# A change to a kernel

A Trainium2 kernel in raw Bass. Each change is traced through the code before it is run; then its result is given, and at the end why.

## The inputs

From the reference program:

~~~python
kernel_name = 'mk_decoder_preln_d1_seqx_r4_1e4f9d'
~~~

The reference program's inputs, by name, type and shape:

~~~text
x: float32 [2, 512, 1024]
ctx_4096: float32 [2, 1024, 1024]
L0_attn_q_codes: int32 [1024, 4096]
L0_attn_q_scales: float32 [8, 4096]
L0_attn_k_codes: int32 [1024, 1024]
L0_attn_k_scales: float32 [8, 1024]
L0_attn_v_codes: int32 [1024, 1024]
L0_attn_v_scales: float32 [8, 1024]
L0_attn_o_codes: int32 [4096, 1024]
L0_attn_o_scales: float32 [32, 1024]
L0_xattn_x1_scale: float32 [1]
L0_xattn_x1_zp: float32 [1]
L0_xattn_x2_scale: float32 [1]
L0_xattn_x2_zp: float32 [1]
L0_ffn_weight: float32 [1024, 1024]
~~~

## The kernel

This version passes the check below. Parts that the changes do not touch are left out, as marked.

~~~python
from contextlib import ExitStack
import numpy as np
import concourse.bass as bass
from concourse import mybir
ALU = mybir.AluOpType
ACT = mybir.ActivationFunctionType
AX_X = mybir.AxisListType.X
F32 = mybir.dt.float32
F16 = mybir.dt.float16
BF16 = mybir.dt.bfloat16
I32 = mybir.dt.int32
P = 128
B, S, D = 2, 512, 1024
NH, NKV, HD, GS = 32, 8, 128, 128
RF = NH // NKV
TT = B * S // P
TB = S // P
KB = D // P
CTX = 1024
NB = D // S
EPS = 1e-5
LN_AT_ONCE = 4
CODE_ZERO = 8.0
SOFT_SCALE = float(HD) ** -0.5
MASKED = -1e30
QMAX = 255.0
Q_MID = 128.0
ROUND = 1.5 * 2.0 ** 23
H_UP = 2.0 ** 10
W_UP = 2.0 ** 12
# ... lines 31 to 33 left out
PIECE = 512
CHUNK = 8 * PIECE
KV_CHUNKS = 4
KV_TILES = 8 * KV_CHUNKS
ROPE_KV = KV_TILES // 2
FIRST_PIECES = 8 * (KV_CHUNKS + 1)
N_PIECES = 8 * (KV_CHUNKS + 2 * NKV)
SLOTS = B * RF
N_SLOTS = NKV * SLOTS
# ... lines 43 to 52 left out
def slot_pieces(i, first, last):
    out, at = [], 0
    for s in range(SLOTS):
        for what in SLOT_PIECES.get(s, []):
            if what[0] == "Q" and s >= RF and last:
                continue
            if s == i and not (what[0] == "Q" and s < RF and first):
                out.append((at, what))
            at += 1
    return out
def piece_at(what, last=False):
    return next(at for s in range(SLOTS) for at, w in slot_pieces(s, False, last) if w == what)
# ... lines 65 to 69 left out
         + [("piece", m) for m in range(2, 6)] + [("roots", TB), ("tile", 0)]
# ... lines 71 to 74 left out
SCORE_AT = {3: 0, 2: 512, 0: 896, 1: 1024}
SCORE_COL = {3: 0, 2: 1, 0: 2, 1: 3}
PROB_UNITS = [[(0, 0)], [(1, 0), (3, 384)], [(2, 0)]]
PROB_AT = {0: 0, 1: 512, 3: 896, 2: 1024}
# ... lines 79 to 85 stand in the diff
        def psum(name):
            return ctx.enter_context(nc.psum_tensor(name, [P, 2, 512], F32))
        def sem(name):
            return ctx.enter_context(nc.semaphore(name))
        x_acc = sb("x_acc", [P, TT, D], F32)
        hT = sb("hT", [P, 2, KB, TT * P], F16)
        k_sb = sb("k_sb", [P, NKV, 2, B * S], F16)
        v_sb = sb("v_sb", [P, NKV, 2, TT, HD], F16)
        w_a = sb("w_a", [P, 2, CHUNK], F16)
# ... lines 95 to 98 left out
        q_sb = sb("q_sb", [P, 2, S], F16)
        rot = sb("rot", [P, S], F32)
        swapped = sb("swapped", [P, S], F32)
        cos_t = sb("cos_t", [P, S], F32)
# ... lines 103 to 108 stand in the diff
        stats = sb("stats", [P, LN_AT_ONCE, NB, 6], F32)
        mean_var = sb("mean_var", [P, LN_AT_ONCE, 2], F32)
        root = sb("root", [P, 4, LN_AT_ONCE], F32)
        neg_max = sb("neg_max", [P, 4], F32)
        row_sum = sb("row_sum", [P, 4], F32)
        row_inv = sb("row_inv", [P, 4], F32)
        scal = sb("scal", [P, 10], F32)
        ones_b = sb("ones_b", [P, P], BF16)
        ctx_raw = sb("ctx_raw", [P, S], F32)
# ... lines 118 to 122 left out
                    v_sb[:, :, :, :, :].rearrange("p h l t d -> p h l (t d)").bitcast(BF16)]
        hT32 = words(hT[:, :, :, :], "p l k t -> p (l k t)", 8)
        wf_raw, wf_sign = [hT32[:, r, :] for r in (0, 1, 5)], [hT32[:, r, :] for r in (2, 6)]
# ... lines 126 to 131 stand in the diff
        h3 = [stage_c[:, :, :].bitcast(F32).rearrange("p r n -> p (r n)"),
              stage_s[:, :, :].rearrange("p r n -> p (r n)")]
        h3_T = w_b[:, :, :].rearrange("p l n -> p (l n)").rearrange("p (r l k t) -> p r l k t", r=4, l=2, k=KB)
        bw_place = [(k_sb[:, 4:7, :, :], 0), (i2_place[1].bitcast(F16)[:, 4:7, :, :], 3),
                    (wa32[:, 0:2, :].bitcast(F16).rearrange("p r (l n) -> p r l n", l=2), 6)]
        def bw_T(k0, k1, l):
            place, first = bw_place[k0 // 3]
# ... lines 139 to 142 left out
        proj_ps, score_ps, probT_ps, out_ps = psum("proj_ps"), psum("score_ps"), psum("probT_ps"), psum("out_ps")
# ... lines 144 to 146 left out
        stage_landed = [sem(f"stage_landed{r}") for r in range(2)]
        piece_scaled = sem("piece_scaled")
        piece_hi = sem("piece_hi")
        piece_done = sem("piece_done")
        own = sem("own")
        own_act = sem("own_act")
        var_ready = sem("var_ready")
        root_ready = sem("root_ready")
        norm_ready = sem("norm_ready")
# ... lines 156 to 161 stand in the diff
        sin_done = sem("sin_done")
        rope_summed = sem("rope_summed")
        rope_hi = sem("rope_hi")
# ... lines 165 to 168 left out
        exp_done = sem("exp_done")
        inv_ready = sem("inv_ready")
# ... lines 171 to 177 left out
        o_done = sem("o_done")
# ... lines 179 to 181 left out
        ctx_landed = sem("ctx_landed")
        ctx_scaled = sem("ctx_scaled")
        ctx_shifted = sem("ctx_shifted")
        ctx_ready = sem("ctx_ready")
# ... lines 186 to 213 left out
        ctx_rows = ctx_in.rearrange("b (k p) d -> (b k) p d", p=P)
        wf_rows = ffn_w.rearrange("(k p) d -> k p d", p=P)
        def piece_region(what):
            kind, a, b = what
# ... lines 218 to 223 stand in the diff
            body(0)
            with eng.Fori(1, CTX_GROUPS + 1) as g:
                body(g, True)
# ... lines 227 to 229 left out
        def ctx_half(g, i):
            q = (g - 1) * SLOTS + i
            dst = i2_place[i // 4][:, bass.ds(g - 1, 1), (i // 2) % 2, (i % 2) * S:(i % 2 + 1) * S]
# ... lines 233 to 235 left out
        def _(sp):
            def load_piece(n, r):
                sp.dma_start(stage_c[:, r, :], codes[bass.ds(n, 1), :, :].rearrange("a p n -> (a p) n"))\
                    .then_inc(stage_landed[r], 16)
                sp.dma_start(stage_s[:, r, :],
                             scales[bass.ds(n, 1), :].broadcast_to([P, PIECE])).then_inc(stage_landed[r], 16)
            for t in range(TB):
                sp.dma_start(x_acc[:, t, :], x_rows[t]).then_inc(x_landed[t], 16)
            load_piece(0, 0)
            load_piece(1, 1)
            for t in range(TB, TT):
                sp.dma_start(x_acc[:, t, :], x_rows[t]).then_inc(x_landed[t], 16)
            with sp.Fori(1, N_PIECES // 2) as m:
# ... lines 249 to 255 stand in the diff
                sp.dma_start(wf_raw[t % 3], wf_rows[t]).then_inc(wf_landed[t % 3], 16)
            for t in range(TT):
                sp.wait_ge(y_ready, 2 * t + 2)
                sp.dma_start(out_rows[t], x_acc[:, t, :]).then_inc(out_stored, 16)
            sp.wait_ge(out_stored, 16 * TT)
        @block.tensor
        def _(pe):
# ... lines 263 to 266 left out
            def proj_tile(n, r, w_at, stat_is_weight, tok, swait):
                w, col = w_at
                if not (isinstance(n, int) and n < 2):
                    pe.wait_ge(proj_swapped, n - 1)
                    pe.wait_ge(proj_read, n - 1)
                pe.wait_ge(*swait)
                for kb in range(KB):
                    if stat_is_weight:
                        stat = lambda l: w[:, l, col + kb * P:col + (kb + 1) * P]
                        mov = lambda l: hT[:, l, kb, tok:tok + S]
                    else:
                        stat = lambda l: hT[:, l, kb, tok:tok + P]
                        mov = lambda l: w[:, l, col + kb * PIECE:col + (kb + 1) * PIECE]
                    last = three_products(proj_ps[:, r, :], stat, mov, kb == 0, kb == KB - 1)
                last.then_inc(proj_done, 1)
            def turn_h(t):
# ... lines 283 to 285 left out
                for u in range(2):
                    for k in range(4):
                        mm = pe.transpose(h_banks[t % 3][:, u, k * P:(k + 1) * P],
                                          hn[:, t % 4, (4 * u + k) * P:(4 * u + k + 1) * P], ident[:, :])
                    mm.then_inc(h_turned, 1)
# ... lines 291 to 301 left out
            pe.wait_ge(h_ready, 2 * TB)
            for n in range(TB):
                kv_tile(n)
                if n == 2:
                    for t in range(TB, TT - 1):
                        turn_h(t)
            turn_h(TT - 1)
# ... lines 309 to 322 stand in the diff
                    pe.wait_ge(proj_ready, p + (ROPE_KV + 1))
                if not (isinstance(p, int) and 3 * p + u < 2):
                    pe.wait_ge(exp_done, p * 3 + (u - 1))
                for qb, off in SCORE_UNITS[u]:
# ... lines 327 to 334 left out
                    mm = pe.matmul(o, q[1], k[0], start=False, stop=True)
                mm.then_inc(s_done, 1)
            def turn(p, i, u):
# ... lines 338 to 342 left out
                for kb, off in PROB_UNITS[u]:
                    for qb in range(kb, TB):
                        mm = pe.transpose(probT_ps[:, r, off + (qb - kb) * P:off + (qb - kb + 1) * P],
                                          prob[:, SCORE_AT[qb] + kb * P:SCORE_AT[qb] + (kb + 1) * P], ident[:, :])
                mm.then_inc(t_done, 1)
            def weigh(p, i, g, r):
# ... lines 349 to 351 left out
                for kb, l, m in order + [(0, 1, 0)]:
                    w = (TB - kb) * P
                    mm = pe.matmul(out_ps[:, r, kb * P:S],
                                   v_sb[:, bass.ds(g, 1), l, b * TB + kb, :].rearrange("p a d -> p (a d)"),
# ... lines 356 to 376 stand in the diff
                small = isinstance(p, int)
                if use == 0 and not (small and p < 2):
                    pe.wait_ge(ao_ready, min(p - 1, N_SLOTS) if small else p - 1)
                if use == 1 and not (small and p <= O_LAG):
                    pe.wait_ge(o_added, p * 2 + (-2 * O_LAG))
                if use == 2:
                    pe.wait_ge(o_added, p * 2 + (1 - 2 * O_LAG))
            def slot(g, i, after_o=lambda k: None):
                p = g * SLOTS + i
                known = isinstance(p, int)
                prev = (g, i - 1) if i else (g - 1, SLOTS - 1)
                nxt = (g, i + 1) if i < SLOTS - 1 else (g + 1, 0)
                has_prev = not (known and (p == 0 or p > N_SLOTS))
# ... lines 390 to 424 stand in the diff
                            pe.wait_ge(cc_ready, h + 1)
                        for k in range(KB):
                            mm = pe.matmul(proj_ps[:, h, :], ones_b[:, :], i2_tile(b * KB + k)[:, h * S:(h + 1) * S],
                                           start=(k == 0), stop=(k == KB - 1))
                        mm.then_inc(col_summed, 1)
            def turn_weights(t):
                pe.wait_ge(wf_ready, t + 1)
                banks = (score_ps, proj_ps)[t % 2]
                if t == 1:
                    pe.wait_ge(cc_ready, B * NB)
                if t >= 2:
                    pe.wait_ge(wf_split, 2 * t - 2)
                for u in range(2):
                    for k in range(4):
                        mm = pe.transpose(banks[:, u, k * P:(k + 1) * P],
                                          wf_out[:, t % 2, (4 * u + k) * P:(4 * u + k + 1) * P], ident[:, :])
                    mm.then_inc(wf_turned, 1)
            def turn_i1(t):
# ... lines 443 to 446 left out
                for k in range(KB):
                    mm = pe.transpose(i1_ps[:, k * P:(k + 1) * P], i1[:, t % 2, k * P:(k + 1) * P], ident_b[:, :])
                mm.then_inc(i1_turned, 1)
            def cross(t):
                b = t // TB
                pe.wait_ge(i1T_ready, t + 1)
                if t == 0:
                    pe.wait_ge(wf_split, 2 * KB)
                for h in range(NB):
                    if t >= 1:
                        pe.wait_ge(x2_ready, 2 * t - 1 + h)
                    for k in range(KB):
                        mm = pe.matmul(score_ps[:, h, :], i1_T[:, t % 2, k, :],
                                       i2_tile(b * KB + k)[:, h * S:(h + 1) * S],
                                       start=(k == 0), stop=(k == KB - 1))
                    mm.then_inc(xat_done, 1)
            def turn_h3(t):
                pe.wait_ge(h3_ready, t + 1)
                for u in range(2):
                    if t == 0:
                        pe.wait_ge(o_added, 2 * N_SLOTS)
                    else:
                        pe.wait_ge(h3_split, 2 * t - 1 + u)
                    for k in range(4):
                        mm = pe.transpose(out_ps[:, u, k * P:(k + 1) * P],
                                          h3[t % 2][:, (4 * u + k) * P:(4 * u + k + 1) * P], ident[:, :])
                    mm.then_inc(h3_turned, 1)
            def dense(t):
                pe.wait_ge(h3_split, 2 * t + 2)
                for h in range(NB):
                    if t >= 1:
                        pe.wait_ge(y_ready, 2 * t - 1 + h)
                    for k in range(KB):
# ... lines 480 to 486 stand in the diff
            each_group(pe, body)
            for i in range(O_LAG):
                if i == O_LAG - 1:
# ... lines 490 to 500 left out
        def _(act):
            act.dma_start(ident[:, :], ident_in).then_inc(const_landed, 16)
            act.dma_start(swapped[:, 0:P], mask_in).then_inc(const_landed, 16)
            act.dma_start(cos_t[:, :], rope_cos).then_inc(const_landed, 16)
            act.dma_start(sin_t[:, :], rope_sin).then_inc(const_landed, 16)
            act.dma_start(scal[:, 0:4], q_scalars.broadcast_to([P, 4])).then_inc(scal_landed, 16)
# ... lines 507 to 511 left out
            def piece(n, r, region, free=None):
                w, col = region
                act.wait_ge(piece_scaled, n + 1)
                if free is not None:
# ... lines 516 to 527 stand in the diff
                    act.wait_ge(*free)
                act.activation(dst, rot[:, :], ACT.Copy).then_inc(rope_hi, 1)
            def h_part(t):
# ... lines 531 to 535 left out
            def kv_piece(m):
                c, j = divmod(m, 8)
                piece(m, m % 2, ((w_a, w_b)[c % 2], j * PIECE), (proj_done, 8 * (c - 1)) if c >= 2 else None)
            def kv_part(n):
# ... lines 540 to 546 stand in the diff
                    act.activation(v_sb[:, (c - 2) * RF:(c - 1) * RF, 0, j, :],
                                   proj_ps[:, n % 2, :].rearrange("p (h d) -> p h d", h=RF), ACT.Copy,
                                   scale=1.0 / (H_UP * W_UP)).then_inc(proj_swapped, 1)
            for what, n in START:
                if what == "roots":
                    next_roots(TB)
                else:
# ... lines 554 to 564 stand in the diff
                r = (3 * i + u) % 2
                act.wait_ge(t_done, p * 3 + (u + 1))
                if u == 0 and not (isinstance(p, int) and p == 0):
                    act.wait_ge(pv_done, p)
                act.activation(probT[:, 0, UNIT_AT[u]:UNIT_AT[u] + UNIT_W[u]], probT_ps[:, r, 0:UNIT_W[u]],
                               ACT.Copy, scale=P_UP).then_inc(probT_hi, 1)
            def exps(p, i, u):
# ... lines 572 to 575 left out
                for qb, off in SCORE_UNITS[u]:
                    w, c = (qb + 1) * P, SCORE_COL[qb]
                    ins = act.activation(prob[:, SCORE_AT[qb]:SCORE_AT[qb] + w], score_ps[:, r, off:off + w], ACT.Exp,
# ... lines 579 to 596 stand in the diff
                pi = (i - 1) % SLOTS
                first, last = first_and_last(g)
                has_prev = not (known and (p == 0 or p > N_SLOTS))
                has_scores = not (known and p >= N_SLOTS)
                has_next = not (known and p >= N_SLOTS - 1)
                if with_ctx:
                    q, _ = ctx_half(g, i)
# ... lines 604 to 628 stand in the diff
                    pb = pi // RF
                    act.wait_ge(pv_done, p)
                    if not (known and p - 1 < SLOTS):
# ... lines 632 to 641 stand in the diff
                    slot(g, i, with_ctx)
            def weight_sums(t):
                act.wait_ge(wf_landed[t % 3], 16 * (t // 3 + 1))
# ... lines 645 to 669 left out
            def i1_T_part(t):
                act.wait_ge(i1_turned, t + 1)
                act.activation(i1_T[:, t % 2, :, :].rearrange("p k t -> p (k t)"),
                               probT_ps[:, 0, :].bitcast(BF16), ACT.Copy).then_inc(i1T_ready, 1)
# ... lines 674 to 704 left out
        def _(pool):
            def sine(n_rope, n):
                pool.wait_ge(proj_swapped, n + 1)
                pool.tensor_tensor(swapped[:, :], swapped[:, :], sin_t[:, :], ALU.mult).then_inc(sin_done, 1)
            def norm(qb):
                at, w, col = SCORE_AT[qb], (qb + 1) * P, SCORE_COL[qb]
                return pool.tensor_tensor(prob[:, at:at + w], prob[:, at:at + w],
                                          row_inv[:, col:col + 1].broadcast_to([P, w]), ALU.mult)
# ... lines 713 to 722 stand in the diff
                    if not (isinstance(p, int) and p >= N_SLOTS - 1):
                        sine(p + 17, p + (KV_TILES + 1))
                    pool.wait_ge(inv_ready, p * 2 + 2)
                    norm(1).then_inc(norm_done, 1)
            each_group(pool, body)
            for t in range(KB + 1):
# ... lines 729 to 732 left out
                if t >= 1:
                    pool.wait_ge(wf_diff, t)
                    pool.tensor_tensor(wf_out[:, (t - 1) % 2, :], wf_out[:, (t - 1) % 2, :], wf_raw[(t - 1) % 3],
                                       ALU.add).then_inc(wf_ready, 1)
        @block.vector
        def _(dve):
# ... lines 739 to 748 left out
            def row_roots(k, last):
# ... lines 750 to 753 left out
                dve.tensor_scalar(root[:, 0, 0:k], mean_var[:, 0:k, 1], EPS, None, ALU.add).then_inc(var_ready, 1)
# ... lines 755 to 758 left out
                then_own(dve.tensor_tensor(root[:, 3, 0:k], root[:, 3, 0:k], root[:, 2, 0:k], ALU.mult))
                then_own(dve.tensor_scalar(root[:, 3, 0:k], root[:, 3, 0:k], -0.5, 1.5, ALU.mult, ALU.add))
                then_own(dve.tensor_tensor(root[:, 3, 0:k], root[:, 3, 0:k], root[:, 2, 0:k], ALU.mult))
# ... lines 762 to 767 stand in the diff
                                         ALU.add, ALU.mult).then_inc(piece_scaled, 1)
            def piece_lo(n, r, region):
                w, col = region
# ... lines 771 to 781 stand in the diff
                dve.tensor_tensor(rot[:, :], rot[:, :], swapped[:, :], ALU.add).then_inc(rope_summed, 1)
# ... lines 783 to 788 stand in the diff
                for m in ms:
                    piece_lo(m, m % 2, ((w_a, w_b)[m // 8 % 2], m % 8 * PIECE))
            def kv_part(n):
# ... lines 792 to 798 stand in the diff
                    dve.wait_ge(proj_swapped, n + 1)
                    dve.scalar_tensor_tensor(
                        v_sb[:, (c - 2) * RF:(c - 1) * RF, 1, j, :],
                        proj_ps[:, n % 2, :].rearrange("p (h d) -> p h d", h=RF), 1.0 / (H_UP * W_UP),
                        v_sb[:, (c - 2) * RF:(c - 1) * RF, 0, j, :], ALU.mult, ALU.subtract)\
                        .then_inc(proj_read, 1)
            def h_stats(first):
                for c in range(TB):
                    dve.wait_ge(x_landed[first + c], 16)
                    ins = row_stats(c, first + c)
                row_roots(TB, ins)
            def h_norm(t):
                if t >= TB:
                    dve.wait_ge(h_turned, 2 * (t - TB) + 2)
                normalise(hn[:, t % TB, :], t, t % TB).then_inc(norm_ready, 1)
            def h_split(t):
                for u in range(2):
                    dve.wait_ge(h_hi, 2 * t + u + 1)
                    dve.scalar_tensor_tensor(hT[:, 1, 4 * u:4 * u + 4, t * P:(t + 1) * P],
                                             h_banks[t % 3][:, u, :].rearrange("p (k t) -> p k t", k=4), H_UP,
                                             hT[:, 0, 4 * u:4 * u + 4, t * P:(t + 1) * P],
                                             ALU.mult, ALU.subtract).then_inc(h_ready, 1)
# ... lines 821 to 835 left out
            dve.tensor_scalar(scal[:, 7:8], scal[:, 3:4], -1.0, Q_MID, ALU.mult, ALU.add)
            dve.tensor_scalar(scal[:, 8:9], scal[:, 3:4], -float(CTX), Q_MID * CTX, ALU.mult, ALU.add)
            dve.tensor_tensor(scal[:, 9:10], scal[:, 0:1], scal[:, 2:3], ALU.mult)
# ... lines 839 to 849 stand in the diff
                rope_lo(p + 16, q_sb[:, 0, :], q_sb[:, 1, :])
            def probT_lo(p, i, u):
                at, w = UNIT_AT[u], UNIT_W[u]
                dve.wait_ge(probT_hi, p * 3 + (u + 1))
                dve.scalar_tensor_tensor(probT[:, 1, at:at + w], probT_ps[:, (3 * i + u) % 2, 0:w], P_UP,
                                         probT[:, 0, at:at + w], ALU.mult, ALU.subtract).then_inc(probT_ready, 1)
            def maxima(p, i, units):
                cols = []
                for u in units:
                    dve.wait_ge(s_done, p * 3 + (u + 1))
                    for qb, off in SCORE_UNITS[u]:
                        c = SCORE_COL[qb]
                        cols.append(c)
                        ins = dve.tensor_reduce(neg_max[:, c:c + 1], score_ps[:, (3 * i + u) % 2, off:off + (qb + 1) * P],
                                                AX_X, ALU.max)
                ins.then_inc(max_raw, 1)
                dve.wait_ge(max_raw, p * 2 + (1 if 0 in units else 2))
                lo, hi = min(cols), max(cols) + 1
                dve.tensor_scalar(neg_max[:, lo:hi], neg_max[:, lo:hi], -SOFT_SCALE, None, ALU.mult)\
                    .then_inc(max_ready, 1)
            def o_add(p, i, k):
                t = (2 * (i - O_LAG) + k) % 16
                tb, nh = TB * (t // 8) + t % 4, (t // 4) % 2
                dve.wait_ge(o_done, p * 2 + (k + 1 - 2 * O_LAG))
                xs = x_acc[:, tb, nh * S:(nh + 1) * S]
                dve.scalar_tensor_tensor(xs, out_ps[:, (3 * i + 2 * k) % 2, :], 1.0 / (O_UP * W_UP), xs,
                                         ALU.mult, ALU.add).then_inc(o_added, 1)
            def slot(g, i, after_o=lambda k: None, with_ctx=False):
                p = g * SLOTS + i
                known = isinstance(p, int)
                pi = (i - 1) % SLOTS
                first, last = first_and_last(g)
                has_prev = not (known and (p == 0 or p > N_SLOTS))
# ... lines 883 to 943 stand in the diff
                for i in range(SLOTS):
                    slot(g, i, with_ctx=with_ctx)
            def weight_diff(t):
                col = t % 2
# ... lines 948 to 952 left out
                dve.scalar_tensor_tensor(wf_out[:, col, :], wf_sign[col], sums[:, 2 + col:3 + col], wf_raw[t % 3],
                                         ALU.mult, ALU.subtract).then_inc(wf_diff, 1)
# ... lines 955 to 965 left out
            def column_part():
                for b in range(B):
                    for h in range(NB):
                        dve.wait_ge(col_summed, b * NB + h + 1)
                        dve.tensor_scalar(cc[:, b, h * S:(h + 1) * S], proj_ps[:, h, :], scal[:, 8:9], scal[:, 6:7],
                                          ALU.add, ALU.mult).then_inc(cc_ready, 1)
# ... lines 972 to 1019 left out
            for t in range(TT):
# ... lines 1021 to 1023 left out
                last = row_stats(0, t)
                if more:
                    last = row_stats(1, t + 2)
# ... lines 1027 to 1039 left out
def _pairs_apart(w):
    r, n = w.shape
    return w.reshape(r, n // HD, HD // 2, 2).transpose(0, 1, 3, 2).reshape(r, n)
def _stream(q, k, v, o, rows):
    q, k = _pairs_apart(q), _pairs_apart(k)
    def heads(w, h, half):
        t = w[:, h * HD:(h + 1) * HD].reshape(KB, rows, HD)[half * 4:half * 4 + 4]
        return t.transpose(1, 0, 2).reshape(rows, PIECE)
    pieces = []
# ... lines 1049 to 1070 left out
def kernel(**inputs):
# ... lines 1072 to 1076 left out
    cos, sin = _rope_tables()
    rows, cols = np.arange(P)[:, None], np.arange(P)[None, :]
    arrays = {
        "x": a["x"],
# ... lines 1081 to 1086 stand in the diff
        "rope_cos": cos,
        "rope_sin": sin,
        "ident": (rows == cols).astype(np.float32),
        "mask": np.where(cols > rows, np.float32(MASKED), np.float32(0.0)),
# ... lines 1091 to 1099 left out
~~~

## The check

Each version is built for the chip and then run in the instruction-level simulator with its race detector on. The run must end, and the outputs must be finite and agree with the reference within bounds. A version can fail by a data race, a semaphore race, a deadlock, NaN or inf, wrong values, a read of memory that it has not written, or a refusal by the build. The simulator fills memory that was never written with NaN and refuses most reads of bytes that still belong to an earlier tile.

## Change 1, to the kernel above

~~~diff
--- before.py
+++ after.py
@@ -79,7 +79,9 @@
 PROB_W = 1280
 UNIT_AT = [0, 512, 1024]
 UNIT_W = [512, 512, 256]
-def build(nc, x_in, ctx_in, codes, scales, q_scalars, ffn_w, rope_cos, rope_sin, ident_in, mask_in, out):
+BY_ACT = (0, 2, 4)
+BY_DVE = (1, 3, 5, 6, 7)
+def build(nc, x_in, ctx_in, codes, scales, q_scales, q_scalars, ffn_w, rope_cos, rope_sin, ident_in, mask_in, out):
     with ExitStack() as ctx:
         def sb(name, shape, dt):
             return ctx.enter_context(nc.sbuf_tensor(name, shape, dt))
@@ -103,6 +105,7 @@
         sin_t = sb("sin_t", [P, S], F32)
         stage_c = sb("stage_c", [P, 2, PIECE], I32)
         stage_s = sb("stage_s", [P, 2, PIECE], F32)
+        q_scale_now = sb("q_scale_now", [P, 2, KB], F32)
         ident = sb("ident", [P, P], F32)
         ident_b = sb("ident_b", [P, P], BF16)
         mask_b = sb("mask_b", [P, P], BF16)
@@ -126,6 +129,9 @@
         wf_out, xn = hT32[:, 3:5, :], [prob[:, 0:D], hT32[:, 6, :]]
         i1 = hT32[:, 7, :].bitcast(BF16).rearrange("p (r n) -> p r n", r=2)
         wa32 = words(w_a[:, :, :], "p l n -> p (l n)", 4)
+        q_acc, q_part = wa32[:, 2, 0:S], [wa32[:, 2, S:2 * S], wa32[:, 3, 0:S]]
+        q_scale_flat = wa32[:, 3, S:S + NH * KB]
+        q_scale = q_scale_flat.rearrange("p (g n) -> p g n", g=NKV)
         cc = wa32[:, 2:4, :]
         i1_T = probT[:, :, :].rearrange("p l n -> p (l n)")[:, 0:2 * D].bitcast(BF16).rearrange(
             "p (r k t) -> p r k t", r=2, k=KB)
@@ -156,6 +162,12 @@
         h_turned = sem("h_turned")
         h_hi = sem("h_hi")
         h_ready = sem("h_ready")
+        q_scale_landed = sem("q_scale_landed")
+        q_scale_ready = sem("q_scale_ready")
+        q_done = sem("q_done")
+        q_taken = sem("q_taken")
+        q_summed = sem("q_summed")
+        q_added = sem("q_added")
         proj_done = sem("proj_done")
         proj_swapped = sem("proj_swapped")
         proj_read = sem("proj_read")
@@ -218,6 +230,10 @@
             return (w_a, (2 * a + b) * PIECE) if kind == "Q" else (w_b, (TB * a + b) * PIECE)
         def body_base(g):
             return g * PER_BODY + BODY_BASE
+        def cut_index(g, what):
+            return g * (TB * NB) + (8 * KV_CHUNKS + TB * what[1] + what[2])
+        def q_free(g, i, what):
+            return (g if i >= RF else g - 1) * (SLOTS * KB) + (RF + what[1] + 1) * KB
         def first_and_last(g):
             return isinstance(g, int) and g == 0, isinstance(g, int) and g == NKV - 1
         def each_group(eng, body):
@@ -249,7 +265,7 @@
                 for r in range(2):
                     sp.wait_ge(piece_done, m * 2 + (r - 1))
                     load_piece(m * 2 + r, r)
-            sp.wait_ge(proj_done, KV_TILES + N_SLOTS)
+            sp.wait_ge(q_done, KB * N_SLOTS)
             for t in range(KB):
                 if t >= 3:
                     sp.wait_ge(wf_ready, t - 2)
@@ -309,14 +325,30 @@
             pe.wait_ge(h_ready, 2 * TT)
             for n in range(TB, KV_TILES):
                 kv_tile(n)
-            def q_tile(p, i, g):
+            def q_block(p, i, g, kb):
                 h, b = i % RF, i // RF
                 if isinstance(g, int) and g == 0:
                     ready = 8 * KV_CHUNKS + 2 * h + 2
                 else:
                     base = body_base(g) if h >= 2 else body_base(g - 1)
                     ready = base + (piece_at(("Q", h, 1)) + 1)
-                proj_tile(p + KV_TILES, i % 2, (w_a, h * KB * P), True, b * S, (piece_done, ready))
+                if kb == 0:
+                    pe.wait_ge(piece_done, ready)
+                if kb < 2:
+                    if isinstance(p, int) and p == 0:
+                        pe.wait_ge(proj_swapped, KV_TILES - 1 + kb)
+                        pe.wait_ge(proj_read, KV_TILES - 1 + kb)
+                    else:
+                        pe.wait_ge(q_summed, p * 5 + (kb - 1))
+                elif kb % 2:
+                    pe.wait_ge(q_summed, p * 5 + kb // 2)
+                else:
+                    pe.wait_ge(q_taken, p * 3 + kb // 2)
+                col = h * KB * P + kb * P
+                for l in range(2):
+                    mm = pe.matmul(proj_ps[:, kb % 2, :], w_a[:, 0, col:col + P], hT[:, l, kb, b * S:(b + 1) * S],
+                                   start=l == 0, stop=l == 1)
+                mm.then_inc(q_done, 1)
             def scores(p, i, g, u):
                 b, r = i // RF, (3 * i + u) % 2
                 if u == 0:
@@ -356,21 +388,22 @@
                                    probT[:, m, PROB_AT[kb]:PROB_AT[kb] + w],
                                    start=(kb, l, m) == (0, 0, 0), stop=(kb, l, m) == (0, 1, 0))
                 mm.then_inc(pv_done, 1)
-            def o_tile(g, i, k, r):
+            def o_tile(g, i, k, r, heads):
                 t = (2 * (i - O_LAG) + k) % 16
                 b, nh, tb = t // 8, (t // 4) % 2, t % 4
                 back = (i - O_LAG) // RF
-                if k == 0:
+                if k == 0 and 0 in heads:
                     pe.wait_ge(ao_ready, g * SLOTS + RF * (back + 1))
                     if b == 0:
                         lastg = isinstance(g, int) and (g if i >= O_LAG else g - 1) == NKV - 1
                         gb = g if i >= O_LAG else g - 1
                         pe.wait_ge(piece_done, body_base(gb) + (piece_at(("O", nh, RF - 1), lastg) + 1))
-                for h in range(RF):
+                for h in heads:
                     mm = three_products(out_ps[:, r, :], lambda l: ao[:, b, h, l, tb * P:(tb + 1) * P],
                                         lambda l: w_b[:, l, (nh * RF + h) * PIECE:(nh * RF + h + 1) * PIECE],
                                         h == 0, h == RF - 1)
-                mm.then_inc(o_done, 1)
+                if RF - 1 in heads:
+                    mm.then_inc(o_done, 1)
             def out_bank(i, use):
                 return (3 * i + use) % 2
             def wait_out_bank(p, use):
@@ -390,35 +423,45 @@
                 has_scores = not (known and p >= N_SLOTS)
                 has_next = not (known and p >= N_SLOTS - 1)
                 has_o = not (known and p < O_LAG)
+                blocks = iter(range(KB if has_next else 0))
+                def next_blocks():
+                    for _ in range(2):
+                        kb = next(blocks, None)
+                        if kb is not None:
+                            q_block(p + 1, nxt[1], nxt[0], kb)
                 if has_prev:
                     turn(p - 1, prev[1], 0)
                     turn(p - 1, prev[1], 1)
+                next_blocks()
                 if has_scores:
                     scores(p, i, g, 0)
                     scores(p, i, g, 1)
+                next_blocks()
                 if has_prev:
                     turn(p - 1, prev[1], 2)
-                if has_next:
-                    q_tile(p + 1, nxt[1], nxt[0])
-                elif has_scores:
+                if has_scores and not has_next:
                     column_sums()
+                if has_o:
+                    wait_out_bank(p, 0)
+                    o_tile(g, i, 0, out_bank(i, 0), (0, 1))
+                next_blocks()
+                if has_o:
+                    o_tile(g, i, 0, out_bank(i, 0), (2, 3))
+                    after_o(0)
+                next_blocks()
                 if has_scores:
                     scores(p, i, g, 2)
-                if has_o:
-                    wait_out_bank(p, 0)
-                    o_tile(g, i, 0, out_bank(i, 0))
-                    after_o(0)
                 if has_prev:
                     wait_out_bank(p, 1)
                     weigh(p - 1, prev[1], prev[0], out_bank(i, 1))
                 if has_o:
                     wait_out_bank(p, 2)
-                    o_tile(g, i, 1, out_bank(i, 2))
+                    o_tile(g, i, 1, out_bank(i, 2), range(RF))
                     after_o(1)
             def column_sums():
                 pe.wait_ge(scal_ready, 1)
                 pe.wait_ge(ctx_ready, 2 * B * KB)
-                pe.wait_ge(proj_read, KV_TILES + N_SLOTS)
+                pe.wait_ge(q_summed, 5 * N_SLOTS)
                 for b in range(B):
                     for h in range(NB):
                         if b:
@@ -480,7 +523,8 @@
                         mm = three_products(proj_ps[:, h, :], lambda l: h3_T[:, t % 2, l, k, :],
                                             lambda l: bw_T(k, k + 1, l)[:, 0, h * S:(h + 1) * S], k == 0, k == KB - 1)
                     mm.then_inc(ffn_done, 1)
-            q_tile(0, 0, 0)
+            for kb in range(KB):
+                q_block(0, 0, 0, kb)
             def body(g, with_ctx=False):
                 for i in range(SLOTS):
                     slot(g, i)
@@ -516,12 +560,11 @@
                     act.wait_ge(*free)
                 act.activation(w[:, 0, col:col + PIECE], stage_s[:, r, :], ACT.Copy, scale=W_UP)\
                     .then_inc(piece_hi, 1)
-            def swap(n, r, rope_n):
-                act.wait_ge(proj_done, n + 1)
+            def swap(src, rope_n):
                 if rope_n is not None:
                     act.wait_ge(rope_summed, rope_n)
-                act.activation(swapped[0:64, :], proj_ps[64:128, r, :], ACT.Copy)
-                act.activation(swapped[64:128, :], proj_ps[0:64, r, :], ACT.Copy).then_inc(proj_swapped, 1)
+                act.activation(swapped[0:64, :], src[64:128, :], ACT.Copy)
+                act.activation(swapped[64:128, :], src[0:64, :], ACT.Copy).then_inc(proj_swapped, 1)
             def rope_part(n_rope, dst, free=None):
                 act.wait_ge(rope_summed, n_rope + 1)
                 if free is not None:
@@ -540,7 +583,8 @@
                 c, j = divmod(n, 8)
                 if c < 2:
                     head, tok = c * RF + j % RF, (j // RF) * S
-                    swap(n, n % 2, n if n else None)
+                    act.wait_ge(proj_done, n + 1)
+                    swap(proj_ps[:, n % 2, :], n if n else None)
                     rope_part(n, k_sb[:, head, 0, tok:tok + S])
                 else:
                     act.wait_ge(proj_done, n + 1)
@@ -554,11 +598,25 @@
                     {"split": h_part, "piece": kv_piece, "tile": kv_part}.get(what, lambda n: None)(n)
             kv_piece(TB + 8)
             for n in range(TB, KV_TILES):
-                if n + 9 < FIRST_PIECES:
+                if n + 9 < 8 * KV_CHUNKS:
                     kv_piece(n + 9)
                 kv_part(n)
-            def q_swap(p, i):
-                swap(p + KV_TILES, i % 2, p + 16)
+                if n == 8 * KV_CHUNKS - 6:
+                    act.wait_ge(proj_done, 8 * (KV_CHUNKS - 1))
+                    act.dma_start(q_scale_flat, q_scales).then_inc(q_scale_landed, 16)
+            def q_take(p, i, kb):
+                act.wait_ge(q_done, p * KB + (kb + 1))
+                if kb == 0:
+                    act.wait_ge(q_scale_ready, p + 1)
+                    act.wait_ge(proj_swapped, p + KV_TILES)
+                    act.wait_ge(proj_read, p + KV_TILES)
+                elif not (isinstance(p, int) and p == 0):
+                    act.wait_ge(q_added, p * 2 + (kb // 2 - 2))
+                act.activation(q_part[kb // 2 - 1] if kb else q_acc, proj_ps[:, kb % 2, :], ACT.Copy,
+                               scale=q_scale_now[:, i % 2, kb:kb + 1]).then_inc(q_taken, 1)
+            def q_swap(p):
+                act.wait_ge(q_summed, p * 5 + 5)
+                swap(q_acc, p + 16)
             def q_hi(p, first):
                 rope_part(p + 16, q_sb[:, 0, :], None if first else (s_done, p * 3))
             def probT_part(p, i, u):
@@ -579,18 +637,14 @@
                                          bias=neg_max[:, c:c + 1], scale=SOFT_SCALE,
                                          accum_out=row_sum[:, c:c + 1])
                 ins.then_inc(exp_done, 1)
-            def cut_piece(g, i, at, what):
-                if what[0] == "O":
-                    if isinstance(g, int) and g == 0:
-                        free = (proj_done, KV_TILES)
-                    elif what[1] == 0:
-                        free = (o_done, g * 16 + (-4))
-                    else:
-                        free = (o_done, g * 16)
+            def cut_piece(g, at, what):
+                if isinstance(g, int) and g == 0:
+                    free = (proj_done, KV_TILES)
+                elif what[1] == 0:
+                    free = (o_done, g * 16 + (-4))
                 else:
-                    gg = g if i >= RF else g - 1
-                    free = (proj_done, gg * SLOTS + (KV_TILES + RF + what[1] + 1))
-                piece(body_base(g) + at, at % 2, piece_region(what), free)
+                    free = (o_done, g * 16)
+                piece(cut_index(g, what), at % 2, piece_region(what), free)
             def slot(g, i, with_ctx=False):
                 p = g * SLOTS + i
                 known = isinstance(p, int)
@@ -604,25 +658,31 @@
                     tile = ctx_rows[bass.ds((g - 1) * 4 + i // 2, 1), :, (i % 2) * S:(i % 2 + 1) * S]
                     act.dma_start(ctx_raw[:, :], tile.rearrange("a p n -> (a p) n")).then_inc(ctx_landed, 16)
                 if has_prev:
-                    for u in range(3):
-                        probT_part(p - 1, pi, u)
+                    probT_part(p - 1, pi, 0)
+                    probT_part(p - 1, pi, 1)
+                if has_next:
+                    q_take(p + 1, (i + 1) % SLOTS, 0)
+                    q_take(p + 1, (i + 1) % SLOTS, 2)
+                if has_prev:
+                    probT_part(p - 1, pi, 2)
                 if has_scores:
                     exps(p, i, 0)
                     exps(p, i, 1)
-                    to_cut = [(g, i, at, what) for at, what in slot_pieces(i, first, last)]
-                    for one in to_cut[:2]:
-                        cut_piece(*one)
+                if has_next:
+                    q_take(p + 1, (i + 1) % SLOTS, 4)
+                if has_scores:
+                    for at, what in slot_pieces(i, first, last):
+                        if what[0] == "O":
+                            cut_piece(g, at, what)
                 if with_ctx:
                     act.wait_ge(ctx_landed, q * 16 + 16)
                     act.activation(ctx_raw[:, :], ctx_raw[:, :], ACT.Identity, scale=scal[:, 5:6],
                                    bias=scal[:, 3:4]).then_inc(ctx_scaled, 1)
                 if has_next:
-                    q_swap(p + 1, (i + 1) % SLOTS)
+                    q_swap(p + 1)
                 if has_scores:
                     exps(p, i, 2)
-                if has_next:
-                    q_hi(p + 1, False)
-                elif has_scores:
+                if not has_next and has_scores:
                     weight_sums(0)
                     weight_sums(1)
                 if has_prev:
@@ -632,10 +692,11 @@
                         act.wait_ge(o_done, g * 16 + (8 * pb - 8) if i else g * 16 - 12)
                     act.activation(ao[:, pb, pi % RF, 0, :], out_ps[:, (3 * i + 1) % 2, :], ACT.Copy,
                                    scale=O_UP / P_UP).then_inc(ao_hi, 1)
-                if has_scores:
-                    for one in to_cut[2:]:
-                        cut_piece(*one)
-            q_swap(0, 0)
+                if has_next:
+                    q_hi(p + 1, False)
+            for kb in BY_ACT:
+                q_take(0, 0, kb)
+            q_swap(0)
             q_hi(0, True)
             def body(g, with_ctx=False):
                 for i in range(SLOTS):
@@ -713,10 +774,19 @@
             pool.wait_ge(const_landed, 16 * 4)
             for n in range(16):
                 sine(n, n)
+            def q_add(p, j):
+                pool.wait_ge(q_taken, p * 3 + (j + 2))
+                pool.wait_ge(q_summed, p * 5 + (j + 2))
+                pool.tensor_tensor(q_acc, q_acc, q_part[j], ALU.add).then_inc(q_added, 1)
+            q_add(0, 0)
+            q_add(0, 1)
             sine(16, KV_TILES)
             def body(g, with_ctx=False):
                 for i in range(SLOTS):
                     p = g * SLOTS + i
+                    if not (isinstance(p, int) and p >= N_SLOTS - 1):
+                        q_add(p + 1, 0)
+                        q_add(p + 1, 1)
                     pool.wait_ge(inv_ready, p * 2 + 1)
                     for qb in (3, 2, 0):
                         norm(qb)
@@ -762,6 +832,12 @@
             def normalise(dst, t, c):
                 return dve.tensor_scalar(dst, x_acc[:, t, :], mean_var[:, c, 0:1], root[:, 3, c:c + 1],
                                          ALU.subtract, ALU.mult)
+            def q_codes(n, r, region, free):
+                w, col = region
+                dve.wait_ge(stage_landed[r], (n - r) * 16 + 32)
+                dve.wait_ge(*free)
+                dve.tensor_scalar(w[:, 0, col:col + PIECE], stage_c[:, r, :], -CODE_ZERO, None, ALU.add)\
+                    .then_inc(piece_done, 1)
             def piece_scale(n, r):
                 dve.wait_ge(stage_landed[r], (n - r) * 16 + 32)
                 dve.scalar_tensor_tensor(stage_s[:, r, :], stage_c[:, r, :], -CODE_ZERO, stage_s[:, r, :],
@@ -771,11 +847,10 @@
                 dve.wait_ge(piece_hi, n + 1)
                 dve.scalar_tensor_tensor(w[:, 1, col:col + PIECE], stage_s[:, r, :], W_UP, w[:, 0, col:col + PIECE],
                                          ALU.mult, ALU.subtract).then_inc(piece_done, 1)
-            def rope_cos(n, n_rope, r):
-                dve.wait_ge(proj_swapped, n + 1)
+            def rope_cos(n_rope, src):
                 if not (isinstance(n_rope, int) and n_rope == 0):
                     dve.wait_ge(proj_ready, n_rope)
-                dve.tensor_tensor(rot[:, :], proj_ps[:, r, :], cos_t[:, :], ALU.mult).then_inc(proj_read, 1)
+                dve.tensor_tensor(rot[:, :], src, cos_t[:, :], ALU.mult).then_inc(proj_read, 1)
             def rope_sum(n, n_rope):
                 dve.wait_ge(sin_done, n_rope + 1)
                 dve.wait_ge(proj_read, n + 1)
@@ -783,6 +858,11 @@
             def rope_lo(n_rope, hi, lo):
                 dve.wait_ge(rope_hi, n_rope + 1)
                 dve.tensor_tensor(lo, rot[:, :], hi, ALU.subtract).then_inc(proj_ready, 1)
+            def q_scales_of(g, i):
+                col = (i % RF) * KB
+                dve.tensor_scalar(q_scale_now[:, i % 2, :],
+                                  q_scale[:, bass.ds(g, 1), col:col + KB].rearrange("p a k -> p (a k)"),
+                                  W_UP, None, ALU.mult).then_inc(q_scale_ready, 1)
             def kv_pieces(ms):
                 for m in ms:
                     piece_scale(m, m % 2)
@@ -792,7 +872,8 @@
                 c, j = divmod(n, 8)
                 if c < 2:
                     head, tok = c * RF + j % RF, (j // RF) * S
-                    rope_cos(n, n, n % 2)
+                    dve.wait_ge(proj_swapped, n + 1)
+                    rope_cos(n, proj_ps[:, n % 2, :])
                     rope_sum(n, n)
                     rope_lo(n, k_sb[:, head, 0, tok:tok + S], k_sb[:, head, 1, tok:tok + S])
                 else:
@@ -839,11 +920,30 @@
             dve.memset(ones_b[:, :], 1.0).then_inc(scal_ready, 1)
             kv_pieces([TB + 8, TB + 9])
             for n in range(TB, KV_TILES):
-                if TB < n < FIRST_PIECES - 9:
-                    kv_pieces([n + 9])
+                m = n + 9
+                if TB < n and m < 8 * KV_CHUNKS:
+                    kv_pieces([m])
+                elif 8 * KV_CHUNKS <= m < FIRST_PIECES:
+                    q_codes(m, m % 2, (w_a, m % 8 * PIECE), (proj_done, 8 * (KV_CHUNKS - 1)))
+                if n == KV_TILES - 1:
+                    dve.wait_ge(q_scale_landed, 16)
+                    q_scales_of(0, 0)
+                    q_scales_of(0, 1)
                 kv_part(n)
-            def q_cos(p, i):
-                rope_cos(p + KV_TILES, p + 16, i % 2)
+            def q_sum_block(p, i, kb):
+                dve.wait_ge(q_done, p * KB + (kb + 1))
+                if kb == 1:
+                    dve.wait_ge(q_scale_ready, p + 1)
+                    dve.wait_ge(q_taken, p * 3 + 1)
+                elif kb in (3, 7):
+                    dve.wait_ge(q_summed, p * 5 + (kb + 1) // 2 + (kb == 7) - 1)
+                else:
+                    dve.wait_ge(q_added, p * 2 + (kb - 4))
+                dve.scalar_tensor_tensor(q_acc, proj_ps[:, kb % 2, :], q_scale_now[:, i % 2, kb:kb + 1], q_acc,
+                                         ALU.mult, ALU.add).then_inc(q_summed, 1)
+            def q_cos(p):
+                dve.wait_ge(q_summed, p * 5 + 5)
+                rope_cos(p + 16, q_acc)
             def q_sum(p):
                 rope_sum(p + KV_TILES, p + 16)
             def q_lo(p):
@@ -883,61 +983,74 @@
                 has_scores = not (known and p >= N_SLOTS)
                 has_next = not (known and p >= N_SLOTS - 1)
                 has_o = not (known and p < O_LAG)
+                def q_sum_blocks(*kbs):
+                    if has_next:
+                        for kb in kbs:
+                            q_sum_block(p + 1, (i + 1) % SLOTS, kb)
+                pieces = slot_pieces(i, first, last) if has_scores else []
+                to_cut = [(body_base(g) + at, at % 2, what) for at, what in pieces if what[0] == "O"]
+                plain = [(body_base(g) + at, at % 2, what) for at, what in pieces if what[0] == "Q"]
                 if has_prev:
                     probT_lo(p - 1, pi, 0)
                     probT_lo(p - 1, pi, 1)
+                if not (known and p >= N_SLOTS - 2):
+                    q_scales_of(g if i < SLOTS - 2 else g + 1, (i + 2) % SLOTS)
+                q_sum_blocks(1)
                 if has_scores:
                     maxima(p, i, (0, 1))
+                q_sum_blocks(3)
                 if has_prev:
                     probT_lo(p - 1, pi, 2)
+                for n, r, what in to_cut:
+                    piece_scale(n, r)
+                q_sum_blocks(5)
                 if has_scores:
-                    todo = [(body_base(g) + at, at % 2, piece_region(what)) for at, what in slot_pieces(i, first, last)]
-                    for n, r, region in todo[:2]:
-                        piece_scale(n, r)
                     dve.wait_ge(exp_done, p * 3 + 2)
                     dve.reciprocal(row_inv[:, 0:3], row_sum[:, 0:3]).then_inc(inv_ready, 1)
-                    for n, r, region in todo[:2]:
-                        piece_lo(n, r, region)
+                for n, r, what in to_cut:
+                    piece_lo(cut_index(g, what), r, piece_region(what))
+                if has_scores and not has_next:
+                    column_part()
+                if has_o:
+                    o_add(p, i, 0)
+                    after_o(0)
+                q_sum_blocks(6, 7)
+                if has_scores:
+                    maxima(p, i, (2,))
+                if has_next:
+                    q_cos(p + 1)
                 if with_ctx:
                     q, dst = ctx_half(g, i)
                     dve.wait_ge(ctx_scaled, q + 1)
                     dve.tensor_scalar(ctx_raw[:, :], ctx_raw[:, :], 0.0, ROUND, ALU.max, ALU.add)\
                         .then_inc(ctx_shifted, 1)
+                if has_scores:
+                    dve.wait_ge(exp_done, p * 3 + 3)
+                    dve.reciprocal(row_inv[:, 3:4], row_sum[:, 3:4]).then_inc(inv_ready, 1)
+                if with_ctx:
                     dve.wait_ge(ctx_shifted, q + 1)
                     dve.tensor_scalar(dst, ctx_raw[:, :], ROUND + QMAX, ROUND + Q_MID, ALU.min, ALU.subtract)\
                         .then_inc(ctx_ready, 1)
-                if has_scores and not has_next:
-                    column_part()
-                if has_scores:
-                    maxima(p, i, (2,))
-                if has_next:
-                    q_cos(p + 1, (i + 1) % SLOTS)
-                if has_scores:
-                    dve.wait_ge(exp_done, p * 3 + 3)
-                    dve.reciprocal(row_inv[:, 3:4], row_sum[:, 3:4]).then_inc(inv_ready, 1)
                 if has_next:
                     q_sum(p + 1)
                 elif has_scores:
                     weight_diff(0)
                     weight_diff(1)
-                if has_o:
-                    o_add(p, i, 0)
-                    after_o(0)
-                if has_next:
-                    q_lo(p + 1)
                 if has_prev:
                     dve.wait_ge(ao_hi, p)
                     dve.scalar_tensor_tensor(ao[:, pi // RF, pi % RF, 1, :], out_ps[:, (3 * i + 1) % 2, :],
                                              O_UP / P_UP, ao[:, pi // RF, pi % RF, 0, :],
                                              ALU.mult, ALU.subtract).then_inc(ao_ready, 1)
-                if has_scores:
-                    for n, r, region in todo[2:]:
-                        piece_scale(n, r)
-                        piece_lo(n, r, region)
+                if has_next:
+                    q_lo(p + 1)
+                for n, r, what in plain:
+                    q_codes(n, r, piece_region(what), (q_done, q_free(g, i, what)))
                 if has_o:
                     o_add(p, i, 1)
                     after_o(1)
-            q_cos(0, 0)
+            for kb in BY_DVE:
+                q_sum_block(0, 0, kb)
+            q_cos(0)
             q_sum(0)
             q_lo(0)
             def body(g, with_ctx=False):
@@ -1081,6 +1194,7 @@
         "ctx": a["ctx_4096"],
         "codes": _stream(w["q_codes"], w["k_codes"], w["v_codes"], w["o_codes"], P),
         "scales": _stream(w["q_scales"], w["k_scales"], w["v_scales"], w["o_scales"], 1)[:, 0, :],
+        "q_scales": _pairs_apart(w["q_scales"]).reshape(KB, NH, HD).transpose(2, 1, 0).reshape(HD, NH * KB),
         "q_scalars": np.concatenate([a[f"L0_xattn_{k}"].reshape(1) for k in ("x1_scale", "x1_zp", "x2_scale", "x2_zp")]
                                     ).reshape(1, 4),
         "ffn_w": a["L0_ffn_weight"],
~~~

### Trace

1. The diff, hunk by hunk.
- Constants and signature: `BY_ACT`, `BY_DVE`, input `q_scales`.
- `q_scale_now`: new SBUF tensor [P,2,8] F32.
- Views of `w_a`: `q_acc`, `q_part`, `q_scale` in rows 2 and 3 of `wa32`.
- Six semaphores; helpers `cut_index`, `q_free`.
- SP: the wait before `wf_raw` moves to `q_done`.
- PE: `q_tile` becomes eight `q_block`s on `proj_ps` banks kb % 2; `o_tile` is split by heads; the slot order changes.
- ACT: `swap(src)`, `q_take`, the scales DMA, cutting of O pieces only.
- Pool: `q_add`. DVE: `q_codes`, `q_scales_of`, `q_sum_block`, a new slot order.
- Host: the `q_scales` array.

2. Do the new views overlap live weights? `w_a` is 2 x 4096 F16, so 4096 words in 4 rows of 1024; rows 2 and 3 are level 1. `q_acc` is row 2 words 0..511, the parts are row 2 words 512..1023 and row 3 words 0..511, and the scales take row 3 words 512..767. These are disjoint. Q now reads only `w_a[:, 0, ...]`. Level 1 was last read by V chunk 2, tiles 16..23. The scale DMA waits `proj_done` 24, and `q_take` waits `q_done`, after all 32 tiles. Tiles 24..31 use `w_b`. No clash.

3. Space. Printed sizes, with the omitted declarations inferred from their uses: 4 x 32768 for `x_acc`, `hT`, `k_sb`, `v_sb`; 49152 for `w_a`, `w_b`, `ao`; 10240 for `prob`, `probT`; 2048 for `q_sb`; 8192 for the rope buffers; 8192 for staging; 512 + 768 for constants; 2048 for `ctx_raw`; 408 for statistics, `scal` and `sums`. That gives 212632, and 212696 with the new 64 bytes. The Trainium skill's SBUF page gives about 208 KiB usable, which is 212992. With the small tensors rounded to 32 bytes it still fits, near 212768. Lines 95 to 98 are left out, so this total is an inference.

4. Host layout and scale. `reshape(KB, NH, HD).transpose(2, 1, 0)` puts head * 8 + kb in the column; the reader takes group g, `col = (i % RF) * KB`, which is head 4g + h. Correct. Codes minus 8 are small integers, exact in F16, so two products (hi and lo of `hT`) replace three. The factor `W_UP`, once in the weights, is now in `q_scale_now`, so Q keeps its magnitude.

5. The eight-block chain, p = 0. ACT kb 0 writes `q_acc` (`q_taken` 1). DVE kb 1 waits `q_taken` 1, giving `q_summed` 1. ACT kb 2 writes part 0 (`q_taken` 2). DVE kb 3 waits `q_summed` 0 + 2 + 0 - 1 = 1, giving 2. Pool add 0 waits 2 and 2, giving `q_added` 1. DVE kb 5 waits `q_added` 1, giving 3. ACT kb 4 gives `q_taken` 3; Pool add 1 waits 3 and 3, giving 2. DVE kb 6 waits `q_added` 2, giving 4; kb 7 waits `q_summed` 4, giving 5. Every read-modify-write of `q_acc` follows its predecessor by semaphore, same-engine ones included.

6. PSUM bank reuse by PE. For p = 0, kb 0 waits 31 tiles read and kb 1 waits 32. For p = 5, kb 0 waits `q_summed` 24, which is kb 6 of p = 4, and kb 1 waits 25, its kb 7. Then kb 2 waits `q_taken` 16 (kb 0), kb 3 `q_summed` 26 (kb 1), kb 4 `q_taken` 17, kb 5 `q_summed` 27, kb 6 `q_taken` 18, kb 7 `q_summed` 28 (kb 5). Each names the reader of the same bank two blocks back, so the collision the skill's PSUM page warns of cannot occur here.

7. Write-after-read between heads. Can `q_take(p, 0)` overwrite `q_acc` while rope reads it? It waits `proj_swapped` p + 32 and `proj_read` p + 32, both reached after head p - 1. Part 0 waits `q_added` 2p - 1 and part 1 waits 2p. `q_scales_of` in slot p rewrites the buffer of head p, whose reads ended in slot p - 1: DVE kb 6 there waited both adds, which waited all three takes. Its count is p + 3 for head p + 2, and the reader asks head + 1. Closed.

8. Piece counters. K and V give `piece_scaled` 32. O pieces use 32 + 8g + 4a + b, so group 0 runs 32..39 and group 7 runs 88..95. Q pieces raise only `piece_done`, from DVE alone. At n = 23..30 DVE converts pieces 32..39 behind `proj_done` 24; tile 23 needs DVE only through tile 21, so this proceeds. `q_free` for head 0 in a late slot of group 0 is (4 + 0 + 1) * 8 = 40 blocks, the last use of that head. Correct.

9. Deadlock within a middle slot. PE: kb 0, 1; scores 0, 1; kb 2, 3; turn 2; O heads 0, 1; kb 4, 5; O heads 2, 3; kb 6, 7; scores 2. ACT takes 0 and 2 before `exps`; scores 1 needs only the previous slot. Take 4 follows `exps` 0 and 1, which need maxima, which DVE runs after kb 1. DVE kb 5 precedes the reciprocal, and nothing before kb 5 needs that reciprocal. Pool's adds come before its norms, and neither add needs a norm. `o_add` 0 waits O heads 2, 3, which follow kb 5 but not kb 6. No cycle appears.

10. Slot placement of pieces. If O(nh, 3) were cut in the very slot whose `o_tile` awaits it, PE would stand before kb 5 while DVE awaits kb 5 before `piece_lo`. A Q piece loaded in the slot that uses it would likewise stick, as would three O pieces in one slot. `SLOT_PIECES` and `O_LAG` are in left-out lines. The release counts permit earlier-slot placements: O half 0 is released by tile 11 of the preceding group, Q heads 2 and 3 by blocks issued in the preceding group. The skipped group-0 Q pieces suit a place at the front. No fault is shown, but the point is not closed.

11. Rope and tail. `sine(p + 17, p + 33)` waits `proj_swapped` p + 34, the swap of head p + 1. `column_sums` waits `q_summed` 320, all bank reads. `cc` overwrites `q_acc` only after DVE's `q_sum` waited `sin_done`, hence ACT's swap. `wf_raw` over `hT` waits `q_done` 512, the last block. Operands: ACT reads PSUM with a [P,1] F32 scale, Pool touches SBUF only, DVE's two-SBUF operands start at partition 0. Legal.

12. Weighing. No printed line yields a fault. The riskiest new access is the in-place sum in `q_acc` shared by three engines, closed by `dve.wait_ge(q_added, p * 2 + (kb - 4))` and `pool.wait_ge(q_summed, p * 5 + (j + 2))`. The remaining risk is a deadlock from the unseen slot table. The forecast is a pass.

Verdict before the run: it passes the check (chance of passing: 72 in 100).

### Result

The version passed the check.

## Why change 1 passed

A near version failed with a data race:

~~~text
RaceCondition: Single-core race (core 0)
WRITE(ctx_raw) without proper synchronization with prior op READ(ctx_raw) which is DVE instruction #427, but this WRITE is only synchronized with DVE instructions through #426. The current op is SDMA packets on HWDGE queue of Activation (qActDynamicHW) engines 0,1,2,3,4,5,6,7,8,9,10,11,12,13,14,15 (#7 on engine 0).
[cut]
~~~

From that version to this one:

~~~diff
--- before.py
+++ after.py
@@ -1010,17 +1010,14 @@
                 for n, r, what in to_cut:
                     piece_lo(cut_index(g, what), r, piece_region(what))
+                if has_scores and not has_next:
+                    column_part()
                 if has_o:
                     o_add(p, i, 0)
                     after_o(0)
                 q_sum_blocks(6, 7)
-                if has_scores and not has_next:
-                    column_part()
                 if has_scores:
                     maxima(p, i, (2,))
                 if has_next:
                     q_cos(p + 1)
-                if has_scores:
-                    dve.wait_ge(exp_done, p * 3 + 3)
-                    dve.reciprocal(row_inv[:, 3:4], row_sum[:, 3:4]).then_inc(inv_ready, 1)
                 if with_ctx:
                     q, dst = ctx_half(g, i)
@@ -1028,4 +1025,11 @@
                     dve.tensor_scalar(ctx_raw[:, :], ctx_raw[:, :], 0.0, ROUND, ALU.max, ALU.add)\
                         .then_inc(ctx_shifted, 1)
+                if has_scores:
+                    dve.wait_ge(exp_done, p * 3 + 3)
+                    dve.reciprocal(row_inv[:, 3:4], row_sum[:, 3:4]).then_inc(inv_ready, 1)
+                if with_ctx:
+                    dve.wait_ge(ctx_shifted, q + 1)
+                    dve.tensor_scalar(dst, ctx_raw[:, :], ROUND + QMAX, ROUND + Q_MID, ALU.min, ALU.subtract)\
+                        .then_inc(ctx_ready, 1)
                 if has_next:
                     q_sum(p + 1)
@@ -1033,8 +1037,4 @@
                     weight_diff(0)
                     weight_diff(1)
-                if with_ctx:
-                    dve.wait_ge(ctx_shifted, q + 1)
-                    dve.tensor_scalar(dst, ctx_raw[:, :], ROUND + QMAX, ROUND + Q_MID, ALU.min, ALU.subtract)\
-                        .then_inc(ctx_ready, 1)
                 if has_prev:
                     dve.wait_ge(ao_hi, p)
~~~

The place that the near version broke is `ctx_raw`. Each context slot has a second DVE read of it, the `ALU.min, ALU.subtract` operation that raises `ctx_ready`. The next slot's ACT block opens with `act.dma_start(ctx_raw[:, :], ...)`, and no wait on `ctx_ready` stands before it.

The order is indirect. That read now precedes `q_sum(p + 1)` on DVE. ACT's last block of the slot, `q_hi(p + 1, False)`, runs `act.wait_ge(rope_summed, n_rope + 1)`, which only that sum can meet. The Trainium skill's PSUM page calls the VectorE queue strict FIFO, so the wait covers the earlier read too. In the kernel before the change the read also stood before `q_cos` and `q_sum`, under the same wait.

The near version put the read after `q_sum(p + 1)`. Its message fits exactly: the DMA write is synchronised through DVE #426, likely the rope sum, and not with #427, likely this read. Moving the read back over `q_sum` restores the cover.

The deciding rule, from the message and the code, is that a wait on a compute instruction's increment covers that instruction and the compute instructions before it on its engine, never the one behind it. The new sum in `q_acc` is ordered by `q_taken`, `q_summed` and `q_added`.

On a chip. No chip run of this version is shown, and a pass in the simulator leaves that open.

The trace in hindsight. The forecast was right, but for incomplete reasons: the trace counted the size of `ctx_raw` but never examined its reuse, and its reload is ordered after the last DVE read only through `rope_summed`. Steps 5 to 7 decided it by ordering the `q_acc` chain, its banks and its reuse; their counts recompute, for example `q_summed` 24 to 28 for head 5.



Step 3's total, 212768 after rounding, rested on left-out declarations; the build's acceptance settles that it fits. Step 10 left the slot table open; the pass shows that no deadlock arises from it in the simulator. Step 1 noted "a new slot order" on DVE, yet no later step followed the moved context reads to the next DMA.

To carry over. When a change reorders instructions on one engine, find every buffer whose reuse by a DMA is ordered only through a later signal of that engine, and check that the last read still stands before that signal.
